# A change to a kernel

A Trainium2 kernel in Tile for eight cores. Each change is traced through the code before it is run; then its result is given, and at the end why.

## The inputs

From the reference program:

~~~python
kernel_name = 'mk_early_fusion_d1_tok_img768_r4_a8b857'
~~~

The reference program's inputs, by name, type and shape, before any split over the cores:

~~~text
x: bfloat16 [32, 224, 224, 3]
txt: bfloat16 [32, 77, 192]
L0_tok_W: bfloat16 [3840, 192]
L0_tok_b: bfloat16 [192]
L0_attn_ln_w: bfloat16 [192]
L0_attn_w_comp: bfloat16 [192, 128]
L0_attn_w_qkv: bfloat16 [128, 576]
L0_attn_w_reso: bfloat16 [128, 48]
L0_attn_qn_w: bfloat16 [16]
L0_attn_kn_w: bfloat16 [16]
L0_attn_w_outgate: bfloat16 [128, 192]
L0_attn_head_decay: bfloat16 [12]
L0_attn_temperature: bfloat16 [1]
L0_attn_w_proj: bfloat16 [192, 192]
L0_attn_memn_w: bfloat16 [192]
L0_attn_ffn_ln_w: bfloat16 [192]
L0_attn_w1: bfloat16 [192, 512]
L0_attn_w2: bfloat16 [192, 512]
L0_attn_w3: bfloat16 [512, 192]
L0_ffn_router_w: bfloat16 [8, 192]
L0_ffn_w1: bfloat16 [8, 192, 768]
L0_ffn_b1: bfloat16 [8, 768]
L0_ffn_w2: bfloat16 [8, 768, 192]
L0_ffn_b2: bfloat16 [8, 192]
~~~

## The kernel

This version passes the check below. Parts that the changes do not touch are left out, as marked.

~~~python
from contextlib import ExitStack, nullcontext
import numpy as np
import concourse.bass as bass
import concourse.tile as tile
from concourse import mybir
F32 = mybir.dt.float32
F16 = mybir.dt.float16
BF16 = mybir.dt.bfloat16
I32 = mybir.dt.int32
ALU = mybir.AluOpType
ACT = mybir.ActivationFunctionType
AX = mybir.AxisListType
ENG = mybir.EngineType
CORES = ("core_a", "core_b", "hbm")
BLOCKS = ((0, 1), (2, 3), (4, 5), (6, 7), (8,))
NB = len(BLOCKS)
ATTN_AT, ATTN_LEN = (0, 12, 35, 60, 85), (50, 60, 60, 60, 55)
MOE_AT, MOE_LEN = (50, 75, 102, 130, 160), (30, 30, 30, 32, 15)
NCOL = 1152
def input_shard_spec():
    return {
        "x": (CORES, None, None, None),
        "txt": (CORES, None, None),
    }
def _constants():
    p = np.arange(128)
    ident = np.eye(128)
    causal = (p[:, None] <= p[None, :]).astype(np.float64)
    block = causal * ((p[:, None] // 32) == (p[None, :] // 32))
    km = np.zeros((128, 4, 17))
    km[p, p // 32, :] = (p % 32 < 16)[:, None]
    c16 = np.concatenate([ident, causal, block, km.reshape(128, -1)], axis=1).astype(np.float16)
    pos = np.stack([p, 128 + p, 256 + p % 32], 1)
    inv = 1.0 / 10000.0 ** (np.arange(0, 16, 2) / 16.0)
    fr = pos[:, :, None] * inv[None, None, :]
    cos = np.concatenate([np.cos(fr), np.cos(fr)], -1)
    sin = np.concatenate([-np.sin(fr), np.sin(fr)], -1)
# ... lines 38 to 42 left out
def kernel(tc: tile.TileContext, ins: dict, outs: list) -> None:
    nc = tc.nc
    out = outs[0]
    V, A, G, PE = nc.vector, nc.scalar, nc.gpsimd, nc.tensor
    c16_np, c32_np = _constants()
    c16_d = nc.inline_tensor(c16_np, name="c16_tab")
    c32_d = nc.inline_tensor(c32_np, name="c32_tab")
    def bc(ap, axis, n):
        ap = ap.unsqueeze(axis)
        shape = list(ap.shape)
        shape[axis] = n
        return ap.to_broadcast(shape)
    with (
        tc.sbuf_pool(name="const", bufs=1) as cp,
        tc.sbuf_pool(name="big", bufs=1) as bp,
        tc.psum_pool(name="psa", bufs=3) as pa_pool,
        tc.psum_pool(name="psb", bufs=2) as pb_pool,
        tc.psum_pool(name="psd", bufs=1) as pd_pool,
        tc.psum_pool(name="psw", bufs=2) as pw_pool,
    ):
        def ps(dtype=F32, b=1):
            pool = pb_pool if b % 2 else pa_pool
            return pool.tile([128, 512 if dtype == F32 else 1024], dtype, name="ps_t", tag="ps")
        def ps2():
            return pw_pool.tile([128, 512], F32, name="pw_t", tag="pw")
        def psd():
            return pd_pool.tile([128, 512], F32, name="pd_t", tag="pd")
        stack = ExitStack()
        patch = ExitStack()
        xp_ = patch.enter_context(tc.sbuf_pool(name="patch", bufs=1))
        xs = xp_.tile([56, 2, 14, 384], BF16, name="xs")
        xv = ins["x"].rearrange("i (y t p) (g x) c -> (i y) t p g (x c)", y=14, t=2, g=14)
        xsv = xs[:].rearrange("q t g (p f) -> q t p g f", p=8)
        wraw = xp_.tile([128, 2, 15, 192], BF16, name="wraw")
        wv = ins["L0_tok_W"].rearrange("(t p k) d -> p t k d", t=2, p=128)
        txs = cp.tile([77, 4, 192], BF16, name="txs")
        c16 = cp.tile([128, c16_np.shape[1]], F16, name="c16")
        c32 = cp.tile([128, c32_np.shape[1]], F32, name="c32")
        wcb = cp.tile([96, 2, 128], BF16, name="wcb")
        wall = cp.tile([128, 816], BF16, name="wall")
        wpb = cp.tile([96, 2, 192], BF16, name="wpb")
        wfb = cp.tile([96, 2, 1024], BF16, name="wfb")
        w3b = cp.tile([128, 4, 192], BF16, name="w3b")
        rwb = cp.tile([8, 192], BF16, name="rwb")
        b2b = cp.tile([8, 192], BF16, name="b2b")
        m1a = bp.tile([128, 8, 768], BF16, name="m1a")
        m1b = bp.tile([128, 8, 768], BF16, name="m1b")
        m2 = bp.tile([128, 8, 6, 192], BF16, name="m2")
        nc.sync.dma_start(c16[:], c16_d[:])
        nc.scalar.dma_start(c32[:], c32_d[:])
        for p in range(8):
            (nc.sync, nc.scalar)[p % 2].dma_start(xsv[:, 0, p], xv[:, 0, p])
        nc.scalar.dma_start(wraw[:, 0], wv[:, 0])
        nc.scalar.dma_start(wraw[:, 1], wv[:, 1])
        for p in range(8):
            nc.sync.dma_start(xsv[:, 1, p], xv[:, 1, p])
        nc.sync.dma_start(txs[:], ins["txt"].rearrange("i t d -> t i d"))
        nc.sync.dma_start(wcb[:], ins["L0_attn_w_comp"].rearrange("(m p) n -> p m n", p=96))
        nc.sync.dma_start(wall[:, 0:576], ins["L0_attn_w_qkv"][:])
        nc.sync.dma_start(wall[:, 576:768], ins["L0_attn_w_outgate"][:])
        nc.sync.dma_start(wall[:, 768:816], ins["L0_attn_w_reso"][:])
        nc.sync.dma_start(wpb[:], ins["L0_attn_w_proj"].rearrange("(m p) n -> p m n", p=96))
        nc.sync.dma_start(wfb[:, :, 0:512], ins["L0_attn_w1"].rearrange("(m p) n -> p m n", p=96))
        nc.sync.dma_start(wfb[:, :, 512:1024], ins["L0_attn_w2"].rearrange("(m p) n -> p m n", p=96))
        nc.sync.dma_start(rwb[:], ins["L0_ffn_router_w"][:])
        nc.sync.dma_start(b2b[:], ins["L0_ffn_b2"][:])
        nc.sync.dma_start(w3b[:], ins["L0_attn_w3"].rearrange("(m p) n -> p m n", p=128))
        G.tensor_copy(m1a[0:1, 0, 0:1], xs[0:1, 1, 0, 336:337])
        G.tensor_copy(m1b[0:1, 0, 0:1], xs[0:1, 1, 0, 336:337])
        G.tensor_copy(m2[0:1, 0, 0, 0:1], xs[0:1, 1, 0, 336:337])
        V.memset(m1b[64:128].rearrange("p e f -> p (e f)").bitcast(F32), 0.0)
        nc.sync.dma_start(m1b[64:65], ins["L0_ffn_b1"][:].unsqueeze(0))
        nc.sync.dma_start(m1a[:], ins["L0_ffn_w1"][:, 0:128].rearrange("e p f -> p e f"))
        nc.sync.dma_start(m1b[0:64], ins["L0_ffn_w1"][:, 128:192].rearrange("e p f -> p e f"))
        for e in range(0, 8, 2):
            nc.sync.dma_start(m2[:, e:e + 2], ins["L0_ffn_w2"][e:e + 2].rearrange("e (j p) d -> p e j d", p=128))
        id16 = c16[:, 0:128]
        causal = c16[:, 128:256]
        blockm = c16[:, 256:384]
        kvm = c16[:, 384:384 + 68]
# ... lines 123 to 126 left out
        def vec2(name, src):
            t = cp.tile([96, 2], BF16, name=name + "_b")
            nc.gpsimd.dma_start(t[:], src.rearrange("(m p) -> p m", p=96), allow_slow_non_contiguous=True)
            f = cp.tile([96, 2], F32, name=name)
            G.tensor_copy(f[:], t[:])
            return f
# ... lines 133 to 136 left out
        def bvec(name, src, n):
            t = cp.tile([128, n], BF16, name=name + "_b")
            nc.gpsimd.dma_start(t[:], src.partition_broadcast(128))
            f = cp.tile([128, n], F32, name=name)
            G.tensor_copy(f[:], t[:])
            return f
# ... lines 143 to 146 left out
        idb = cp.tile([128, 128], BF16, name="idb")
        V.tensor_copy(idb[:], id16)
        dummy = psd()
        def warm(rhs, n):
            with tc.high_priority(offset=-100000):
                for _ in range(n):
                    PE.matmul(dummy[:, 0:rhs.shape[-1]], lhsT=id16, rhs=rhs, start=True, stop=True)
        warm(c16[:, 0:452], 22)
        def rsqrt(y, x, n):
            xi = x.bitcast(I32)
            t = wk.tile([128, 72], I32, name="rs_t", tag="rs_t")
            y0 = wk.tile([128, 72], I32, name="rs_y", tag="rs_y")
            u = wk.tile([128, 72], F32, name="rs_u", tag="rs_u")
# ... lines 160 to 169 left out
        fw, wL, wR, wG, cL, cR = (
            xp_.tile([128, 2, 3, 192], F16, name="w_" + n) for n in ("in", "l", "r", "g", "cl", "cr"))
        for t in range(2):
            W0, W1, W2, W3, W4 = (w5[:, t, k] for k in range(5))
            WP, WQ = (W1, W3) if t == 0 else (W2, W4)
            s12, s34, hp_ = (
                xp_.tile([128, 3, 192], F16, name="s%d" % n, tag="s%d" % n, bufs=2) for n in range(3))
# ... lines 177 to 187 left out
        xT = xp_.tile([128, 6, 14, 56], BF16, name="xT")
        for t in range(2):
            xg = xs[:, t].rearrange("q g (f c) -> q g c f", c=3)
            for c in range(3):
                pt = pw_pool.tile([128, 1024], BF16, name="pt", tag="pw")
# ... lines 193 to 197 left out
        hT = bp.tile([96, 2, NCOL], F16, name="hT")
# ... lines 199 to 203 left out
        started = set()
        def tmm(m, hf, oap, lhsT, rhs, last=False):
            st = (m, hf) not in started
            started.add((m, hf))
            PE.matmul(oap, lhsT=lhsT, rhs=rhs, start=st, stop=last, skip_group_check=True)
# ... lines 209 to 243 left out
        patch.close()
        wk = stack.enter_context(tc.sbuf_pool(name="work", bufs=2, reuse_waits="tile"))
        wqk = cp.tile([128, 384], BF16, name="wqk")
        G.tensor_copy(wqk[:].rearrange("p (s d h) -> p s h d", s=2, d=16),
                      wall[:, 0:384].rearrange("p (s h d) -> p s h d", s=2, h=12))
        wl = cp.tile([96, 2, 128], F16, name="wl")
        for m in range(2):
            V.tensor_scalar(wl[:, m], wcb[:, m], lnw[:, m:m + 1], 0.5, ALU.mult, ALU.mult)
        ones = cp.tile([96, 96], F16, name="ones")
        V.memset(ones[:], 1.0)
        pm = ps()
        for m in range(2):
            PE.matmul(pm[0:96, 0:128], lhsT=ones[:], rhs=wl[:, m], start=m == 0, stop=m == 1)
        wcc = cp.tile([96, 2, 128], F16, name="wcc")
        for m in range(2):
            V.scalar_tensor_tensor(wcc[:, m], pm[0:96, 0:128], -1.0 / 192.0, wl[:, m], ALU.mult, ALU.add)
        wp = cp.tile([96, 2, 192], F16, name="wp")
        wf = cp.tile([96, 2, 1024], F16, name="wf")
        for m in range(2):
            V.tensor_scalar(wp[:, m], wpb[:, m], memw[:, m:m + 1], 0.5, ALU.mult, ALU.mult)
            V.tensor_scalar(wf[:, m], wfb[:, m], ffw[:, m:m + 1], None, ALU.mult)
        rp = ps(BF16)
        PE.transpose(rp[:, 0:8], rwb[:, 0:128], idb[0:8, 0:8])
        PE.transpose(rp[0:64, 8:16], rwb[:, 128:192], idb[0:8, 0:8])
        rT = cp.tile([128, 2, 8], BF16, name="rT")
        V.tensor_copy(rT[:, 0], rp[:, 0:8])
        V.tensor_copy(rT[0:64, 1], rp[0:64, 8:16])
        ctab = cp.tile([128, 3, 2, 16, 12], F16, name="ctab")
        stab = cp.tile([128, 3, 2, 16, 12], F16, name="stab")
        for j, w in enumerate((qw, kw)):
            cw = cp.tile([128, 3, 16], F16, name="cw%d" % j)
            sw = cp.tile([128, 3, 16], F16, name="sw%d" % j)
            G.tensor_tensor(cw[:], cosv, bc(w[:], 1, 3), ALU.mult)
            G.tensor_tensor(sw[:, :, 0:8], sinv[:, :, 0:8], bc(w[:, 8:16], 1, 3), ALU.mult)
            G.tensor_tensor(sw[:, :, 8:16], sinv[:, :, 8:16], bc(w[:, 0:8], 1, 3), ALU.mult)
            G.tensor_copy(ctab[:, :, j], bc(cw[:], 3, 12))
            G.tensor_copy(stab[:, :, j], bc(sw[:], 3, 12))
        dk = cp.tile([128, 12], F32, name="dk")
        A.activation(dk[:], hdec[:], ACT.Tanh, scale=0.5)
        V.tensor_scalar(dk[:], dk[:], 0.325, 0.625, ALU.mult, ALU.add)
        V.tensor_scalar(dk[:], dk[:], 1e-5, 0.999, ALU.max, ALU.min)
        dtt = cp.tile([128, 12], F32, name="dtt")
        V.tensor_scalar(dtt[:], dk[:], -1.0, 1.0, ALU.mult, ALU.add)
        lnd = cp.tile([128, 12], F32, name="lnd")
        A.activation(lnd[:], dk[:], ACT.Ln)
        dtab = cp.tile([128, 3, 24], F32, name="dtab")
        for j in range(3):
            A.activation(dtab[:, j, 0:12], lnd[:], ACT.Exp, scale=posv[:, j:j + 1])
        dtmp = cp.tile([128, 3, 12], F32, name="dtmp")
        V.tensor_scalar(dtmp[:], dtab[:, :, 0:12], 1e-8, None, ALU.add)
        V.reciprocal(dtmp[:], dtmp[:])
        V.tensor_tensor(dtab[:, :, 12:24], dtmp[:], bc(dtt[:], 1, 3), ALU.mult)
        dtb = cp.tile([128, 3, 24], BF16, name="dtb")
        V.tensor_copy(dtb[:], dtab[:])
        yTa = bp.tile([128, NCOL], F16, name="yTa")
        yTb = bp.tile([128, NCOL], F16, name="yTb")
        with tc.high_priority(offset=-1000):
            G.memset(yTb[64:128, :], 0.0)
            G.memset(yTb[64:65, :], 1.0)
        kv = bp.tile([128, 4, 2, 3, 68], BF16, name="kv")
        accs = bp.tile([128, 9, 192], F32, name="accs")
        wes = bp.tile([128, 9, 8], F32, name="wes")
        qd = bp.tile([128, 9, 24, 32], BF16, name="qd")
        vg = bp.tile([128, 9, 12, 17], F16, name="vg")
        with tc.high_priority(offset=-1000):
            G.memset(qd[:, :, :, 16:32], 0.0)
            G.memset(vg[:, :, :, 16:17], 1.0)
        res = bp.tile([128, 9, 192], BF16, name="res")
        mhalf = cp.tile([128, 8], F32, name="mhalf")
        G.memset(mhalf[:], -0.5)
        def attn(b):
            ts = BLOCKS[b]
            TB = len(ts)
            i0 = ts[0]
            ib = slice(i0, i0 + TB)
            pb_ = slice(2, 3) if i0 == 8 else slice(0, 2)
            bcol = 128 * i0
            hx = wk.tile([128, TB, 192], F16, name="hx", tag="hx")
            hp = ps(F16, b)
            for j in range(TB):
                for m in range(2):
                    PE.transpose(hp[:, 192 * j + 96 * m:192 * j + 96 * m + 96],
                                 hT[:, m, bcol + 128 * j:bcol + 128 * j + 128], id16[0:96, 0:96])
            A.copy(hx[:].rearrange("p t d -> p (t d)"), hp[:, 0:192 * TB])
            zp = ps(b=b)
            for j in range(TB):
                for m in range(2):
                    PE.matmul(zp[:, 128 * j:128 * j + 128], lhsT=hT[:, m, bcol + 128 * j:bcol + 128 * j + 128],
                              rhs=wcc[:, m], start=m == 0, stop=m == 1, skip_group_check=True)
            st = wk.tile([128, TB, 2], F32, name="st", tag="st")
            for j in range(TB):
                s6 = wk.tile([128, 6], F32, name="s6", tag="s6", bufs=4)
                V.bn_stats(s6[:], hx[:, j])
                V.bn_aggr(st[:, j], s6[:])
            rx = wk.tile([128, 2, TB], F32, name="rx", tag="rx")
            rs = wk.tile([128, 2, TB], F32, name="rs", tag="rs")
            G.tensor_scalar(rx[:, 1], st[:, :, 1], 1.0 + 1e-6, 1e-11, ALU.mult, ALU.add)
            G.tensor_scalar(rx[:, 0], st[:, :, 1], 1e-5, None, ALU.add)
            G.tensor_tensor(rs[:], rx[:], mhalf[:, 0:2 * TB].rearrange("p (a t) -> p a t", a=2), ALU.pow)
            zh = wk.tile([128, TB, 128], F16, name="zh", tag="zh")
            V.tensor_tensor(zh[:], zp[:, 0:128 * TB].rearrange("p (t d) -> p t d", t=TB), bc(rs[:, 1], 2, 128), ALU.mult)
            tz = wk.tile([128, TB, 128], F16, name="tz", tag="tz")
            A.activation(tz[:], zh[:], ACT.Tanh)
            lat = wk.tile([128, TB, 128], F16, name="lat", tag="lat")
            V.scalar_tensor_tensor(lat[:], tz[:], 1.0, zh[:], ALU.add, ALU.mult)
            xa = wk.tile([128, TB, 192], F16, name="xa", tag="xa")
            for j in range(TB):
                G.tensor_scalar(xa[:, j], hx[:, j], st[:, j, 0:1], rs[:, 0, j:j + 1], ALU.subtract, ALU.mult)
            G.tensor_tensor(accs[:, ib], hx[:], xa[:], ALU.add)
            yield
            lp = ps(F16, b)
            for j in range(TB):
                PE.transpose(lp[:, 128 * j:128 * j + 128], lat[:, j], id16)
            latT = wk.tile([128, 128 * TB], F16, name="latT", tag="latT")
            A.copy(latT[:], lp[:, 0:128 * TB])
            qk = wk.tile([128, TB, 2, 16, 12], F16, name="qk", tag="qk", bufs=1)
            ssq = wk.tile([128, TB, 24], F32, name="ssq", tag="ssq")
            tg = wk.tile([128, TB, 240], F16, name="tg", tag="tg")
            sog = wk.tile([128, TB, 192], F16, name="sog", tag="sog")
            vt = wk.tile([128, TB, 192], F16, name="vt", tag="vt")
            for j in range(TB):
                lj = latT[:, 128 * j:128 * j + 128]
                q_ps = ps(b=b)
                PE.matmul(q_ps[:, 0:384], lhsT=lj, rhs=wqk[:], start=True, stop=True)
                sq = wk.tile([128, 2, 16, 12], F32, name="sq", tag="sq")
                A.activation(sq[:].rearrange("p s d h -> p (s d h)"), q_ps[:, 0:384], ACT.Square, scale=0.25)
                A.copy(qk[:, j].rearrange("p s d h -> p (s d h)"), q_ps[:, 0:384])
                V.tensor_reduce(ssq[:, j].rearrange("p (s h) -> p s h", s=2), sq[:].rearrange("p s d h -> p s h d"), AX.X,
                                ALU.add)
                v_ps = ps(b=b)
                PE.matmul(v_ps[:, 0:432], lhsT=lj, rhs=wall[:, 384:816], start=True, stop=True)
                A.activation(tg[:, j], v_ps[:, 192:432], ACT.Tanh, scale=0.5)
                A.copy(vt[:, j], v_ps[:, 0:192])
                V.scalar_tensor_tensor(sog[:, j], tg[:, j, 0:192], 1.0, v_ps[:, 192:384], ALU.add, ALU.mult)
                yield
            rq = wk.tile([128, TB * 24], F16, name="rq", tag="rq")
            V.tensor_scalar(ssq[:], ssq[:], 1e-6, None, ALU.add)
            rsqrt(rq[:], ssq[:].rearrange("p t h -> p (t h)"), 24 * TB)
            th = tg[:, :, 192:240].rearrange("p t (h c) -> p t h c", c=4)
            dph = wk.tile([128, TB, 12], F32, name="dph", tag="dph")
            a0 = wk.tile([128, TB, 12], F32, name="a0", tag="a0")
            a1 = wk.tile([128, TB, 12], F32, name="a1", tag="a1")
            gate = wk.tile([128, TB, 12], F32, name="gate", tag="gate")
            G.tensor_tensor(dph[:], th[:, :, :, 1], th[:, :, :, 3], ALU.subtract)
            G.tensor_scalar(a0[:], th[:, :, :, 0], 0.5, 0.5, ALU.mult, ALU.add)
            G.tensor_scalar(a1[:], th[:, :, :, 2], 0.5, 0.5, ALU.mult, ALU.add)
            G.tensor_tensor(a0[:], a0[:], a1[:], ALU.mult)
            qn = wk.tile([128, 2 * TB, 16, 12], F16, name="qn", tag="qn")
            q4 = qk[:].rearrange("p t s d h -> p (t s) d h")
            V.tensor_tensor(qn[:], q4, bc(rq[:].rearrange("p (s h) -> p s h", h=12), 2, 16), ALU.mult)
            t1 = wk.tile([128, 2 * TB, 16, 12], F16, name="t1", tag="t1")
            t2 = wk.tile([128, 2 * TB, 16, 12], F16, name="t2", tag="t2")
# ... lines 396 to 422 left out
            on = wk.tile([128, TB, 192], F16, name="on", tag="on")
            so = wk.tile([128, TB], F32, name="so", tag="so")
            yield
            for j, i in enumerate(ts):
# ... lines 427 to 432 left out
                qT = wk.tile([128, 3, 128], BF16, name="qT", tag="qT")
                kT = wk.tile([128, 3, 128], BF16, name="kT", tag="kT")
                A.copy(qT[:].rearrange("p c t -> p (c t)"), tq[:, 0:384])
                V.tensor_copy(kT[:].rearrange("p c t -> p (c t)"), tk[:, 0:384])
                S = wk.tile([128, 4, 3, 128], BF16, name="S", tag="S")
# ... lines 438 to 470 left out
                if i < 8:
# ... lines 472 to 474 left out
                    for n, s in enumerate(srcs):
                        for c in range(3):
                            PE.matmul(kp[:, 68 * c:68 * c + 68],
                                      lhsT=qd[:, s, 12 + 4 * c:16 + 4 * c].rearrange("p h d -> p (h d)"),
                                      rhs=vg[:, s, 4 * c:4 * c + 4].rearrange("p h d -> p (h d)"),
                                      start=n == 0 and c == 0, stop=n == len(srcs) - 1, skip_group_check=True)
                    V.tensor_tensor(kv[:, im, half], kp[:, 0:204].rearrange("p (c n) -> p c n", c=3),
                                    bc(kvm, 1, 3), ALU.mult)
                o3 = op[:, 0:204].rearrange("p (h e) -> p h e", e=17)
                den = wk.tile([128, 12], F32, name="den", tag="den")
                V.tensor_scalar(den[:], o3[:, :, 16], 1e-5, None, ALU.max)
                V.reciprocal(den[:], den[:])
                V.tensor_tensor(on[:, j].rearrange("p (h e) -> p h e", e=16), o3[:, :, 0:16], bc(den[:], 2, 16), ALU.mult)
                junk = wk.tile([128, 192], F16, name="junk", tag="junk")
                A.activation(junk[:], on[:, j], ACT.Square, scale=float(192.0 ** -0.5), accum_out=so[:, j:j + 1])
                yield
            ro = wk.tile([128, TB], F32, name="ro", tag="ro")
            G.tensor_scalar(so[:], so[:], 1e-6, None, ALU.add)
            G.tensor_tensor(ro[:], so[:], mhalf[:, 0:TB], ALU.pow)
            ot = ps(F16, b)
            for j in range(TB):
                for m in range(2):
                    PE.transpose(ot[0:96, 128 * (TB * m + j):128 * (TB * m + j) + 128], on[:, j, 96 * m:96 * m + 96], id16)
            oT = wk.tile([96, 2, 128 * TB], F16, name="oT", tag="oT")
            A.copy(oT[:].rearrange("p m t -> p (m t)"), ot[0:96, 0:256 * TB])
            x1 = wk.tile([128, TB, 192], F32, name="x1", tag="x1", bufs=1)
            so2 = wk.tile([128, TB], F32, name="so2", tag="so2")
            for j, i in enumerate(ts):
                ap_ = ps(b=b)
                for m in range(2):
                    PE.matmul(ap_[:, 0:192], lhsT=oT[:, m, 128 * j:128 * j + 128], rhs=wp[:, m], start=m == 0, stop=m == 1)
                at = wk.tile([128, 192], F32, name="at", tag="at")
                V.scalar_tensor_tensor(at[:], ap_[:, 0:192], ro[:, j:j + 1], sog[:, j], ALU.mult, ALU.mult)
                V.tensor_tensor(x1[:, j], at[:], xa[:, j], ALU.add)
                G.tensor_tensor(accs[:, i], at[:], accs[:, i], ALU.add)
                junk2 = wk.tile([128, 192], F16, name="junk2", tag="junk")
                A.activation(junk2[:], x1[:, j], ACT.Square, scale=float(192.0 ** -0.5), accum_out=so2[:, j:j + 1])
            yield
            ro2 = wk.tile([128, TB], F32, name="ro2", tag="ro2")
            G.tensor_scalar(so2[:], so2[:], 1e-6, None, ALU.add)
            G.tensor_tensor(ro2[:], so2[:], mhalf[:, 0:TB], ALU.pow)
            xn = wk.tile([128, TB, 192], F16, name="xn", tag="xn")
            for j in range(TB):
                V.tensor_scalar(xn[:, j], x1[:, j], ro2[:, j:j + 1], None, ALU.mult)
            xt = ps(F16, b)
            for j in range(TB):
                for m in range(2):
                    PE.transpose(xt[0:96, 128 * (TB * m + j):128 * (TB * m + j) + 128], xn[:, j, 96 * m:96 * m + 96], id16)
            xnT = wk.tile([96, 2, 128 * TB], F16, name="xnT", tag="xnT")
            A.copy(xnT[:].rearrange("p m t -> p (m t)"), xt[0:96, 0:256 * TB])
            yield
            nt = 128 * TB
            gT = wk.tile([128, 4, nt], F16, name="gT", tag="gT", bufs=1)
            for fc in range(4):
                pa, pb = ps(b=b), ps(b=b)
                for m in range(2):
                    PE.matmul(pa[:, 0:nt], lhsT=wf[:, m, 128 * fc:128 * fc + 128], rhs=xnT[:, m],
# ... lines 532 to 535 left out
                sa = wk.tile([128, nt], F16, name="sa", tag="sa")
                A.activation(sa[:], pa[:, 0:nt], ACT.Tanh, scale=0.5)
                V.scalar_tensor_tensor(sa[:], sa[:], 1.0, pa[:, 0:nt], ALU.add, ALU.mult)
                V.tensor_tensor(gT[:, fc], pb[:, 0:nt], sa[:], ALU.mult)
                yield
            mv = wk.tile([128, TB, 2], F32, name="mv", tag="mv")
            for j, i in enumerate(ts):
                fp = ps(b=b)
                for fc in range(4):
                    PE.matmul(fp[:, 0:192], lhsT=gT[:, fc, 128 * j:128 * j + 128], rhs=w3b[:, fc],
                              start=fc == 0, stop=fc == 3)
                V.scalar_tensor_tensor(accs[:, i], fp[:, 0:192], 0.5, accs[:, i], ALU.mult, ALU.add)
                s6 = wk.tile([128, 6], F32, name="s6b", tag="s6", bufs=4)
                V.bn_stats(s6[:], accs[:, i])
                V.bn_aggr(mv[:, j], s6[:])
            yield
            rv = wk.tile([128, TB], F32, name="rv", tag="rv")
            G.tensor_scalar(rv[:], mv[:, :, 1], 1e-5, None, ALU.add)
            G.tensor_tensor(rv[:], rv[:], mhalf[:, 0:TB], ALU.pow)
            y = wk.tile([128, TB, 192], F16, name="y", tag="y")
            for j, i in enumerate(ts):
                V.tensor_scalar(y[:, j], accs[:, i], mv[:, j, 0:1], rv[:, j:j + 1], ALU.subtract, ALU.mult)
            bs = slice(bcol, bcol + nt)
            yp = ps(F16, b)
            for j in range(TB):
                PE.transpose(yp[:, 128 * j:128 * j + 128], y[:, j, 0:128], id16)
                PE.transpose(yp[0:64, nt + 128 * j:nt + 128 * j + 128], y[:, j, 128:192], id16)
            V.tensor_copy(yTa[:, bs], yp[:, 0:nt])
            A.copy(yTb[0:64, bs], yp[0:64, nt:2 * nt])
            yield
            lg = ps(b=b)
            for j in range(TB):
                cs = slice(bcol + 128 * j, bcol + 128 * j + 128)
                PE.matmul(lg[:, 8 * j:8 * j + 8], lhsT=yTa[:, cs], rhs=rT[:, 0], start=True, stop=False,
                          skip_group_check=True)
                PE.matmul(lg[:, 8 * j:8 * j + 8], lhsT=yTb[0:64, cs], rhs=rT[0:64, 1], start=False, stop=True,
                          skip_group_check=True)
            ls = wk.tile([128, TB, 8], F32, name="ls", tag="ls")
            mx = wk.tile([128, TB, 8], F32, name="mx", tag="mx")
            V.tensor_copy(ls[:].rearrange("p t e -> p (t e)"), lg[:, 0:8 * TB])
            for j in range(TB):
                V.max(mx[:, j], ls[:, j])
            nb = wk.tile([128, TB], F32, name="nb", tag="nb")
            tw = wk.tile([128, TB, 8], F32, name="tw", tag="tw")
            V.tensor_tensor(nb[:], mx[:, :, 0], mx[:, :, 1], ALU.add)
            V.scalar_tensor_tensor(tw[:], ls[:], 2.0, bc(nb[:], 2, 8), ALU.mult, ALU.subtract)
            A.activation(tw[:], tw[:], ACT.Tanh, scale=0.5)
            ge = wk.tile([128, TB, 8], F32, name="ge", tag="ge")
            V.tensor_tensor(ge[:], ls[:], bc(mx[:, :, 1], 2, 8), ALU.is_ge)
            V.tensor_scalar(tw[:], tw[:], 0.5, 0.5, ALU.mult, ALU.add)
            w8 = wes[:, ib]
            V.tensor_tensor(w8, tw[:], ge[:], ALU.mult)
            w16 = wk.tile([128, TB, 8], F16, name="w16", tag="w16")
            V.tensor_copy(w16[:], w8)
            wt = ps(F16, b)
            for j in range(TB):
                PE.transpose(wt[0:8, 128 * j:128 * j + 128], w16[:, j], id16)
            wT = wk.tile([8, nt], F16, name="wT", tag="wT")
            A.copy(wT[:], wt[0:8, 0:nt])
            for j, i in enumerate(ts):
                bpm = ps(b=b)
                PE.matmul(bpm[:, 0:192], lhsT=wT[:, 128 * j:128 * j + 128], rhs=b2b[:], start=True, stop=True)
                bw = wk.tile([128, 192], F32, name="bw", tag="at")
                A.copy(bw[:], bpm[:, 0:192])
                G.tensor_tensor(accs[:, i], bw[:], accs[:, i], ALU.add)
            yield
        def moe(b):
            ts = BLOCKS[b]
            nt = 128 * len(ts)
            bs = slice(128 * ts[0], 128 * ts[0] + nt)
            hh = {}
            def up(e, k):
                if k == 0:
                    hh[e] = wk.tile([128, 6, nt], BF16, name="hh", tag="hh")
                w = ps2()
                for s in range(2):
                    fs = slice(256 * k + 128 * s, 256 * k + 128 * s + 128)
                    wo = w[:, nt * s:nt * s + nt]
                    PE.matmul(wo, lhsT=m1a[:, e, fs], rhs=yTa[:, bs], start=True, stop=False, skip_group_check=True)
                    PE.matmul(wo, lhsT=m1b[:, e, fs], rhs=yTb[:, bs], start=False, stop=True, skip_group_check=True)
                A.activation(hh[e][:, 2 * k:2 * k + 2].rearrange("p s t -> p (s t)"), w[:, 0:2 * nt], ACT.Gelu)
            def down(e, j):
                i = ts[j]
                dp = psd()
                for f in range(6):
                    PE.matmul(dp[:, 0:192], lhsT=hh[e][:, f, 128 * j:128 * j + 128], rhs=m2[:, e, f],
                              start=f == 0, stop=f == 5)
                dst = accs[:, i] if e < 7 else res[:, i]
                V.scalar_tensor_tensor(dst, dp[:, 0:192], wes[:, i, e:e + 1], accs[:, i], ALU.mult, ALU.add)
            for k in range(3):
                up(0, k)
                yield
            for e in range(8):
                for k in range(3):
                    if e < 7:
                        up(e + 1, k)
                    if k < len(ts):
                        down(e, k)
                    yield
        groups = [list(range(8))]
        ov = out.rearrange("(r i) t d -> t r i d", i=4)
        def finish(b):
            ts = BLOCKS[b]
            n = len(ts)
            ev = wk.tile([128, 8, n * 192], BF16, name="ev", tag="ev", bufs=1)
            with tc.collective(replica_groups=groups, shared_outs=[ev[:]], sems=1) as cc:
                (recv,) = cc.sems
                inc = cc.remote_dma_broadcast_einops(
                    ev[:], res[:, ts[0]:ts[0] + n].rearrange("p t d -> p (t d)"), remote_sem=recv,
                    repeat="R p f -> S p R f")
                cc.wait_inc(recv, inc, acquire=[ev[:]])
            for j, i in enumerate(ts):
                if i < 8:
                    im, half = divmod(i, 2)
                    nc.sync.dma_start(ov[128 * half:128 * half + 128, :, im], ev[:, :, 192 * j:192 * j + 192])
                else:
                    for im in range(4):
                        (nc.sync, nc.scalar)[im % 2].dma_start(ov[256:273, :, im], ev[32 * im:32 * im + 17, :, 192 * j:192 * j + 192])
        plan = []
        for b in range(NB):
            plan.append((ATTN_AT[b], 0, b, attn(b), ATTN_LEN[b] / 22.0))
            plan.append((MOE_AT[b], 1, b, moe(b), MOE_LEN[b] / 27.0))
        while plan:
            plan.sort(key=lambda q: q[:3])
            t, kind, b, gen, dt = plan.pop(0)
            with tc.high_priority(offset=2000) if (kind, b) == (0, 0) else nullcontext():
                step = next(gen, "end")
            if step == "end":
                if kind == 1:
                    finish(b)
                continue
            plan.append((t + dt, kind, b, gen, dt))
        stack.close()
~~~

## The check

Each version is built for the chip and then run in the instruction-level simulator with its race detector on. The run must end, and the outputs must be finite and agree with the reference within bounds. A version can fail by a data race, a semaphore race, a deadlock, NaN or inf, wrong values, a read of memory that it has not written, or a refusal by the build. The simulator fills memory that was never written with NaN and refuses most reads of bytes that still belong to an earlier tile. Tile gives a tile its slot at its first write; tiles of one tag take their slots in the order in which the code first writes them, while other ready work may be reordered; a deadlock over slots is found when the kernel is built.

## Change 1, to the kernel above

~~~diff
--- before.py
+++ after.py
@@ -15,7 +15,13 @@
 BLOCKS = ((0, 1), (2, 3), (4, 5), (6, 7), (8,))
 NB = len(BLOCKS)
 ATTN_AT, ATTN_LEN = (0, 12, 35, 60, 85), (50, 60, 60, 60, 55)
-MOE_AT, MOE_LEN = (50, 75, 102, 130, 160), (30, 30, 30, 32, 15)
+MOE_AT, MOE_LEN = {0: 50, 1: 75, 4: 150}, {0: 30, 1: 30, 4: 15}
+SPARSE = (2, 3)
+SPARSE_AT, SPARSE_LEN = 122, 50
+T0 = BLOCKS[SPARSE[0]][0]
+NS = sum(len(BLOCKS[b]) for b in SPARSE)
+NSLOT = (2 * 128 * NS - 8) // 128 + 8
+ROW = 260
 NCOL = 1152
 def input_shard_spec():
     return {
@@ -55,6 +61,7 @@
     with (
         tc.sbuf_pool(name="const", bufs=1) as cp,
         tc.sbuf_pool(name="big", bufs=1) as bp,
+        tc.tile_pool(name="dram", bufs=1, space=bass.MemoryType.DRAM) as dp_,
         tc.psum_pool(name="psa", bufs=3) as pa_pool,
         tc.psum_pool(name="psb", bufs=2) as pb_pool,
         tc.psum_pool(name="psd", bufs=1) as pd_pool,
@@ -309,6 +316,33 @@
             G.memset(qd[:, :, :, 16:32], 0.0)
             G.memset(vg[:, :, :, 16:17], 1.0)
         res = bp.tile([128, 9, 192], BF16, name="res")
+        yr = bp.tile([128, NS, 2, ROW], F16, name="yr")
+        ybuf = dp_.tile([(8 * NS + 1) * 128, ROW], F16, name="ybuf")
+        obuf = dp_.tile([NS * 256, 192], F32, name="obuf")
+        empty = bp.tile([128, ROW], F16, name="empty")
+        iota8 = cp.tile([128, 8], F32, name="iota8")
+        first8 = cp.tile([128, 8], F32, name="first8")
+        thr = cp.tile([1, 8, NS], F32, name="thr")
+        slots = cp.tile([1, NSLOT], F32, name="slots")
+        ones128 = cp.tile([128, 128], F16, name="ones128")
+        macc = cp.tile([128, NS + 1, 8], F16, name="macc")
+        iti = cp.tile([128, 64], I32, name="iti")
+        with tc.high_priority(offset=-2000):
+            G.memset(yr[:, :, :, 192:193], 1.0)
+            G.memset(yr[:, :, :, 193:256], 0.0)
+            G.iota(yr[:, :, :, 258:260].bitcast(I32), [[256, NS], [1, 2], [1, 1]], base=0, channel_multiplier=2)
+            G.memset(empty[:, 0:258], 0.0)
+            G.iota(empty[:, 258:260].bitcast(I32), [[1, 1]], base=1 << 20, channel_multiplier=0)
+            G.iota(iti[:, 0:8], [[1, 8]], base=0, channel_multiplier=0)
+            G.tensor_copy(iota8[:], iti[:, 0:8])
+            G.tensor_scalar(first8[:], iota8[:], 128.0 * NS, -1.0, ALU.mult, ALU.add)
+            G.iota(iti[0:1, 8:8 + NS], [[128, NS]], base=0, channel_multiplier=0)
+            G.tensor_copy(thr[:], bc(iti[0:1, 8:8 + NS], 1, 8))
+            G.iota(iti[0:1, 24:24 + NSLOT], [[1, NSLOT]], base=0, channel_multiplier=0)
+            G.tensor_copy(slots[:], iti[0:1, 24:24 + NSLOT])
+            G.memset(ones128[:], 1.0)
+            G.memset(macc[:, 0], 0.0)
+            nc.sync.dma_start(ybuf[:].rearrange("(n p) c -> p n c", p=128), bc(empty[:], 1, 8 * NS + 1))
         mhalf = cp.tile([128, 8], F32, name="mhalf")
         G.memset(mhalf[:], -0.5)
         def attn(b):
@@ -552,9 +586,16 @@
             rv = wk.tile([128, TB], F32, name="rv", tag="rv")
             G.tensor_scalar(rv[:], mv[:, :, 1], 1e-5, None, ALU.add)
             G.tensor_tensor(rv[:], rv[:], mhalf[:, 0:TB], ALU.pow)
-            y = wk.tile([128, TB, 192], F16, name="y", tag="y")
+            sparse = b in SPARSE
+            if sparse:
+                js = slice(i0 - T0, i0 - T0 + TB)
+                y = yr[:, js, 0]
+            else:
+                y = wk.tile([128, TB, 192], F16, name="y", tag="y")
             for j, i in enumerate(ts):
-                V.tensor_scalar(y[:, j], accs[:, i], mv[:, j, 0:1], rv[:, j:j + 1], ALU.subtract, ALU.mult)
+                V.tensor_scalar(y[:, j, 0:192], accs[:, i], mv[:, j, 0:1], rv[:, j:j + 1], ALU.subtract, ALU.mult)
+            if sparse:
+                G.tensor_copy(yr[:, js, 1, 0:192], yr[:, js, 0, 0:192])
             bs = slice(bcol, bcol + nt)
             yp = ps(F16, b)
             for j in range(TB):
@@ -575,16 +616,58 @@
             V.tensor_copy(ls[:].rearrange("p t e -> p (t e)"), lg[:, 0:8 * TB])
             for j in range(TB):
                 V.max(mx[:, j], ls[:, j])
-            nb = wk.tile([128, TB], F32, name="nb", tag="nb")
-            tw = wk.tile([128, TB, 8], F32, name="tw", tag="tw")
-            V.tensor_tensor(nb[:], mx[:, :, 0], mx[:, :, 1], ALU.add)
-            V.scalar_tensor_tensor(tw[:], ls[:], 2.0, bc(nb[:], 2, 8), ALU.mult, ALU.subtract)
-            A.activation(tw[:], tw[:], ACT.Tanh, scale=0.5)
-            ge = wk.tile([128, TB, 8], F32, name="ge", tag="ge")
-            V.tensor_tensor(ge[:], ls[:], bc(mx[:, :, 1], 2, 8), ALU.is_ge)
-            V.tensor_scalar(tw[:], tw[:], 0.5, 0.5, ALU.mult, ALU.add)
             w8 = wes[:, ib]
-            V.tensor_tensor(w8, tw[:], ge[:], ALU.mult)
+            if not sparse:
+                nb = wk.tile([128, TB], F32, name="nb", tag="nb")
+                tw = wk.tile([128, TB, 8], F32, name="tw", tag="tw")
+                V.tensor_tensor(nb[:], mx[:, :, 0], mx[:, :, 1], ALU.add)
+                V.scalar_tensor_tensor(tw[:], ls[:], 2.0, bc(nb[:], 2, 8), ALU.mult, ALU.subtract)
+                A.activation(tw[:], tw[:], ACT.Tanh, scale=0.5)
+                ge = wk.tile([128, TB, 8], F32, name="ge", tag="ge")
+                V.tensor_tensor(ge[:], ls[:], bc(mx[:, :, 1], 2, 8), ALU.is_ge)
+                V.tensor_scalar(tw[:], tw[:], 0.5, 0.5, ALU.mult, ALU.add)
+                V.tensor_tensor(w8, tw[:], ge[:], ALU.mult)
+            else:
+                ix = wk.tile([128, TB, 8], mybir.dt.uint32, name="ix", tag="ix")
+                for j in range(TB):
+                    V.max_index(ix[:, j], mx[:, j], ls[:, j])
+                ixf = wk.tile([128, TB, 2], F32, name="ixf", tag="ixf")
+                V.tensor_copy(ixf[:], ix[:, :, 0:2])
+                hot = wk.tile([128, TB, 2, 8], F32, name="hot", tag="hot")
+                V.tensor_tensor(hot[:].rearrange("p t k e -> p (t k) e"), bc(iota8[:], 1, 2 * TB),
+                                bc(ixf[:].rearrange("p t k -> p (t k)"), 2, 8), ALU.is_equal)
+                both = wk.tile([128, TB, 8], F16, name="both", tag="both")
+                V.tensor_tensor(both[:], hot[:, :, 0], hot[:, :, 1], ALU.add)
+                rk = ps(b=b)
+                for j in range(TB):
+                    n = i0 - T0 + j
+                    V.tensor_tensor(macc[:, n + 1], macc[:, n], both[:, j], ALU.add)
+                    PE.matmul(rk[:, 8 * j:8 * j + 8], lhsT=causal, rhs=both[:, j], start=True, stop=False,
+                              skip_group_check=True)
+                    PE.matmul(rk[:, 8 * j:8 * j + 8], lhsT=ones128[:], rhs=macc[:, n], start=False, stop=True,
+                              skip_group_check=True)
+                off = wk.tile([128, TB, 8], F32, name="off", tag="off")
+                V.tensor_tensor(off[:], rk[:, 0:8 * TB].rearrange("p (t e) -> p t e", t=TB), bc(first8[:], 1, TB), ALU.add)
+                hoff = wk.tile([128, TB, 2, 8], F32, name="hoff", tag="hoff")
+                V.tensor_tensor(hoff[:], hot[:], bc(off[:], 2, 2), ALU.mult)
+                rowf = wk.tile([128, TB * 2], F32, name="rowf", tag="rowf")
+                V.tensor_reduce(rowf[:], hoff[:].rearrange("p t k e -> p (t k) e"), AX.X, ALU.add)
+                rowi = wk.tile([128, TB * 2], mybir.dt.uint32, name="rowi", tag="rowi")
+                V.tensor_copy(rowi[:], rowf[:])
+                dm = wk.tile([128, TB, 1], F32, name="dm", tag="dm")
+                V.tensor_tensor(dm[:], mx[:, :, 0:1], mx[:, :, 1:2], ALU.subtract)
+                A.activation(dm[:], dm[:], ACT.Tanh, scale=0.5)
+                wv_ = [yr[:, js, k, 256:258].bitcast(F32) for k in range(2)]
+                for k in range(2):
+                    V.tensor_scalar(wv_[k], dm[:], 0.5 - k, 0.5, ALU.mult, ALU.add)
+                for j in range(TB):
+                    for k in range(2):
+                        G.indirect_dma_start(ybuf[:], bass.IndirectOffsetOnAxis(rowi[:, 2 * j + k:2 * j + k + 1], 0),
+                                             yr[:, i0 - T0 + j, k], None)
+                w2_ = wk.tile([128, TB, 8], F32, name="w2_", tag="w2_")
+                G.tensor_tensor(w2_[:], hot[:, :, 1], wv_[1].to_broadcast([128, TB, 8]), ALU.mult)
+                G.tensor_tensor(w8, hot[:, :, 0], wv_[0].to_broadcast([128, TB, 8]), ALU.mult)
+                G.tensor_tensor(w8, w8, w2_[:], ALU.add)
             w16 = wk.tile([128, TB, 8], F16, name="w16", tag="w16")
             V.tensor_copy(w16[:], w8)
             wt = ps(F16, b)
@@ -632,6 +715,82 @@
                     if k < len(ts):
                         down(e, k)
                     yield
+        def experts():
+            cn = ps(b=1)
+            PE.matmul(cn[0:1, 0:8], lhsT=ones128[:, 0:1], rhs=macc[:, NS], start=True, stop=True)
+            full = wk.tile([1, 8, NS], F32, name="full", tag="full", bufs=1)
+            V.tensor_tensor(full[:], bc(cn[0:1, 0:8], 2, NS), thr[:], ALU.is_gt)
+            nt_ = wk.tile([1, 3, 8], F32, name="nt_", tag="nt_", bufs=1)
+            V.tensor_reduce(nt_[:, 0], full[:], AX.X, ALU.add)
+            V.tensor_tensor_scan(nt_[:, 1], iota8[0:1], nt_[:, 0], 0.0, ALU.bypass, ALU.add)
+            V.tensor_scalar(nt_[:, 2], nt_[:, 0], -1.0, float(NS), ALU.mult, ALU.add)
+            past = wk.tile([1, 2, NSLOT, 8], F32, name="past", tag="past", bufs=1)
+            V.tensor_tensor(past[:, 0], bc(slots[:], 2, 8), bc(nt_[:, 1], 1, NSLOT), ALU.is_ge)
+            V.tensor_tensor(past[:, 1], past[:, 0], bc(nt_[:, 2], 1, NSLOT), ALU.mult)
+            where = wk.tile([1, 2, NSLOT], F32, name="where", tag="where", bufs=1)
+            V.tensor_reduce(where[:].rearrange("p a s -> p (a s)"), past[:].rearrange("p a s e -> p (a s) e"), AX.X, ALU.add)
+            V.tensor_tensor(where[:, 1], where[:, 1], slots[:], ALU.add)
+            V.tensor_scalar(where[:, 0], where[:, 0], 7.0, None, ALU.min)
+            V.tensor_scalar(where[:, 1], where[:, 1], 8.0 * NS, None, ALU.min)
+            wi = wk.tile([1, 2, NSLOT], I32, name="wi", tag="wi", bufs=1)
+            V.tensor_copy(wi[:], where[:])
+            yb3 = ybuf[:].rearrange("(n p) c -> n p c", p=128)
+            st_ = {}
+            def load(s):
+                yg = wk.tile([128, ROW], F16, name="yg", tag="yg", bufs=5)
+                r = nc.sync.value_load(wi[0:1, 1, s:s + 1], min_val=0, max_val=8 * NS)
+                nc.sync.dma_start(yg[:], yb3[bass.ds(r, 1)].rearrange("o p c -> (o p) c"))
+                st_[s] = [yg]
+            def up(s, hf):
+                if hf == 0:
+                    yg = st_[s][0]
+                    tp_ = ps(F16, 1)
+                    for m in range(2):
+                        PE.transpose(tp_[:, 128 * m:128 * m + 128], yg[:, 128 * m:128 * m + 128], id16)
+                    yt = wk.tile([128, 2, 128], F16, name="yt", tag="yt")
+                    V.tensor_copy(yt[:].rearrange("p m t -> p (m t)"), tp_[:, 0:256])
+                    h_ = wk.tile([128, 6, 128], BF16, name="hs", tag="hs")
+                    e = nc.tensor.value_load(wi[0:1, 0, s:s + 1], min_val=0, max_val=7)
+                    st_[s] += [yt, h_, e]
+                yg, yt, h_, e = st_[s]
+                w = ps2()
+                for c in range(3):
+                    fs = slice(384 * hf + 128 * c, 384 * hf + 128 * c + 128)
+                    wo = w[:, 128 * c:128 * c + 128]
+                    for m, mt in enumerate((m1a, m1b)):
+                        PE.matmul(wo, lhsT=mt[:, bass.ds(e, 1), fs].rearrange("p o f -> p (o f)"), rhs=yt[:, m],
+                                  start=m == 0, stop=m == 1, skip_group_check=True)
+                A.activation(h_[:, 3 * hf:3 * hf + 3].rearrange("p s t -> p (s t)"), w[:, 0:384], ACT.Gelu)
+            def down(s):
+                yg, yt, h_, e = st_.pop(s)
+                dp = psd()
+                for f in range(6):
+                    PE.matmul(dp[:, 0:192], lhsT=h_[:, f],
+                              rhs=m2[:, bass.ds(e, 1), f].rearrange("p o d -> p (o d)"), start=f == 0, stop=f == 5)
+                og = wk.tile([128, 192], F32, name="og", tag="og", bufs=3)
+                V.tensor_scalar(og[:], dp[:, 0:192], yg[:, 256:258].bitcast(F32), None, ALU.mult)
+                G.indirect_dma_start(obuf[:], bass.IndirectOffsetOnAxis(yg[:, 258:260].bitcast(mybir.dt.uint32), 0),
+                                     og[:], None, bounds_check=NS * 256 - 1, oob_is_err=False)
+            for s in range(3):
+                load(s)
+            yield
+            for s in range(NSLOT + 1):
+                if s + 3 < NSLOT:
+                    load(s + 3)
+                for hf in range(2):
+                    if s < NSLOT:
+                        up(s, hf)
+                    if hf == 0 and s > 0:
+                        down(s - 1)
+                    yield
+            ob = wk.tile([128, NS, 2, 192], F32, name="ob", tag="ob", bufs=1)
+            obv = obuf[:].rearrange("(j p k) d -> p j k d", p=128, k=2)
+            for j in range(NS):
+                (nc.sync, nc.scalar)[j % 2].dma_start(ob[:, j], obv[:, j])
+            for j in range(NS):
+                V.tensor_tensor(ob[:, j, 0], ob[:, j, 0], ob[:, j, 1], ALU.add)
+                V.tensor_tensor(res[:, T0 + j], ob[:, j, 0], accs[:, T0 + j], ALU.add)
+            yield
         groups = [list(range(8))]
         ov = out.rearrange("(r i) t d -> t r i d", i=4)
         def finish(b):
@@ -653,16 +812,18 @@
                         (nc.sync, nc.scalar)[im % 2].dma_start(ov[256:273, :, im], ev[32 * im:32 * im + 17, :, 192 * j:192 * j + 192])
         plan = []
         for b in range(NB):
-            plan.append((ATTN_AT[b], 0, b, attn(b), ATTN_LEN[b] / 22.0))
-            plan.append((MOE_AT[b], 1, b, moe(b), MOE_LEN[b] / 27.0))
+            plan.append((ATTN_AT[b], 0, (), attn(b), ATTN_LEN[b] / 22.0, -b))
+            if b not in SPARSE:
+                plan.append((MOE_AT[b], 1, (b,), moe(b), MOE_LEN[b] / 27.0, 1))
+        plan.append((SPARSE_AT, 1, SPARSE, experts(), SPARSE_LEN / (2.0 * NSLOT + 4), 1))
         while plan:
             plan.sort(key=lambda q: q[:3])
-            t, kind, b, gen, dt = plan.pop(0)
-            with tc.high_priority(offset=2000) if (kind, b) == (0, 0) else nullcontext():
+            t, kind, done, gen, dt, pr = plan.pop(0)
+            with tc.high_priority(offset=2000) if pr == 0 else nullcontext():
                 step = next(gen, "end")
             if step == "end":
-                if kind == 1:
+                for b in done:
                     finish(b)
                 continue
-            plan.append((t + dt, kind, b, gen, dt))
+            plan.append((t + dt, kind, done, gen, dt, pr))
         stack.close()
~~~

### Trace

1. The diff in order.
 - Constants: `SPARSE = (2, 3)`, so `T0 = 4`, `NS = 4`, `NSLOT = 1016 // 128 + 8 = 15`, `ROW = 260`.
 - A DRAM pool is added.
 - New tiles: `yr`, `ybuf`, `obuf`, `empty`, `iota8`, `first8`, `thr`, `slots`, `ones128`, `macc`, `iti`, all but `obuf` given first contents by GpSimd and one sync DMA.
 - `attn`: for sparse blocks `y` becomes a view of `yr`, copied into copy 1.
 - Router: top-two one-hot, rank matmuls in `rk`, row numbers, scatters to `ybuf`, new `wes`.
 - `experts()`: slot table, register loads, up/down matmuls with dynamic expert, scatter to `obuf`, gather to `res`.
 - Plan: tuples carry `done` and `pr`.

2. Are all bytes of `yr` written before a scatter reads them? A row holds 260 halves. Columns 0:192 come from `V.tensor_scalar(y[:, j, 0:192]...)` for k=0 and the GpSimd copy for k=1. Column 192 is 1, 193:256 are 0, 256:258 are the weight through `wv_[k]`, and 258:260 are the iota. The sum is complete. Byte 516 is divisible by 4 and the row pitch is 520 bytes, so both 32-bit views are aligned.

3. Row numbers. `causal` as `lhsT` sums p <= m, an inclusive rank, and `ones128` with `macc[:, n]` adds the counts of earlier tiles. First trip: n=0, `macc[:, 0]` is zero from the memset. Last: n=3, `macc[:, 4]` holds the totals per partition, at most 4, exact in F16. `first8` is 512e - 1, so the first token of expert e gets 512e and the last possible gets 512e + 511. The top row is 4095, and `ybuf` has 33 * 128 = 4224 rows. A token's two experts differ, so no destination repeats inside or across scatters.

4. Does the second `start=True` in `rk` spoil the first group? For j=1 it clears the written-bits of the bank, but the j=0 group has already had both matmuls, in program order on the tensor engine. The Trainium skill's PSUM page says bits are cleared and data stays. The same covers the three column groups of `w` in `up`, whose 384 columns fit one bank.

5. Slot table by hand, with counts (200, 0, 128, ...). `full` gives 2, 0, 1 tiles, since 128 > 128 is false for the second tile. `nt_[:, 1]` is meant as the running end: 2, 2, 3. For s=2, experts 0 and 1 are past, so expert 2; place = 2 + (4-2) + (4-0) = 8 = 4*2. For s beyond the total, place = s + 32 - total >= 32, clipped to 32, the spare block that stays empty; the expert is clipped to 7. The largest number of tiles is 7 + 8 = 15, equal to `NSLOT`.

6. Is the running end really a running sum? `V.tensor_tensor_scan(nt_[:, 1], iota8[0:1], nt_[:, 0], 0.0, ALU.bypass, ALU.add)` needs `bypass` to hand on the state and not `iota8`. Were `iota8` handed on, ends would be e + nt[e], some tiles would be skipped and `obuf` rows would stay unwritten. The Trainium skill does not say which operand passes; the printed lines leave this open. It remains the chief doubt.

7. `empty` rows: columns 0:258 zero, index 1 << 20. In `down`, weight 0 gives zeros and `bounds_check=1023, oob_is_err=False` drops the row. Live rows carry 256j + 2p + k from the iota, matching `"(j p k) d"`. The 1024 rows of `obuf` are each written exactly once, so `ob` reads only written rows.

8. The scatter writes `ybuf` after the filling DMA, and `load` reads after all scatters. These are DRAM tiles, so the tracked write and read orders become semaphore waits; program order must put attn(3) before `experts()`. Block 0 bounds the attention steps: MoE 0 starts at 50, the time of step 22, and already depended on that order. Step 22 of block 3 falls at 60 + 22 * 60/22 = 120, before `SPARSE_AT` 122.

9. Could tags lock? At slot s, `load(s + 3)` comes before `down(s - 1)`, so `yg` for s-1, s, s+1, s+2, s+3 are live: five, against `bufs=5`. The first writer needing an old slot waits for `down(s-2)`, already emitted. `hs` holds s and s-1 with two buffers; `yt` of s-1 is finished by then. `dp` uses the single `pd` slot and is drained by `og` each time. `cn` and `tp_` take `psb`, which attn(4) (even) does not use.

10. Operand legality. `yg[:, 128:256]` transposes to y's last 64 columns, the one, and zeros, fitting `m1b` whose row 64 is the bias. F16 moving against BF16 stationary occurs in `moe` too, and each is a non-fp32 type that goes through the array at one element per cell. `full`, `off` and `og` each take one PSUM tensor. GpSimd touches no PSUM in the new lines. `wv_[k]` and `yg[:, 256:258].bitcast(F32)` are `[128, 1]`-style scalars or broadcasts in SBUF. Register offsets select only a free dimension of `m1a`, `m1b`, `m2`; the loaded ranges 0..7 and 0..32 are within bounds.

11. Could the halves of a weight look like NaN when `yr` is moved as F16? The low half of an fp32 weight may have all exponent bits set. The only F16 readers of columns 256:260 are copying DMAs with the same type; the transposes stop at column 256. A copy keeps the bytes, so no arithmetic meets them. Whether a check inspects copied halves cannot be read here.

12. Weights: tanh((m1-m2)/2) times 0.5 plus 0.5 and its complement are the two-way softmax of the earlier form. `w8` still feeds the `b2b` bias into `accs`, and `res` adds both expert parts to `accs` afterwards. The values agree.

13. Space. New permanent bytes are about 5.6 KB; work tiles (`ob` 6144, `yg` about 2720, `og` 2304, `hs` 3072, `yt` 1024, `past` 960, small ones) about 17 KB. The visible rest is near 176 KB against 208 KB; hidden tiles prevent an exact total, and the visible slack is over 9 KB.

14. Plan: `pr` is `-b`, so only attn(0) gets the raised priority, as before. The experts yield 1 + 32 + 1 = 34 times, matching `2 * NSLOT + 4`. Block 4 ends at 165, before 172, so `finish(4)` precedes `finish(2)`; the order is static, hence equal on all cores, and `ev` reuse stays covered by its tracked accesses and `acquire`.

15. Weighing: no fault is established. The riskiest new access is the read of `obuf`, closed by fifteen slots covering every row and the iota index. The scan's bypass is the doubt that lowers the forecast; a failure there would show as unwritten `obuf` rows or wrong values. The forecast is a pass.

Verdict before the run: it passes the check (chance of passing: 64 in 100).

### Result

The version produced NaN or inf.

~~~text
concourse.bass_interp.WorkerFailure: Worker process crashed during simulation: 6 (exit code 1), 8 (exit code 1)
Worker 6 raised bass_rust.NonfiniteError: yr_590 has 4 nan elements, 0.01201923076923077%
(The other workers' errors are in this exception's `raised`, and on stderr.)
~~~

## Trying a fix

Step 11 raised this: 4 nan elements at 0.01201923% means 33280 = 128 * 260, one `yr[:, i0 - T0 + j, k]` scatter source read as F16. The weight's low half must stay finite; rounding to F16 before `wv_` guarantees that for `yg` too.

~~~diff
--- before.py
+++ after.py
@@ -659,6 +659,8 @@
                 A.activation(dm[:], dm[:], ACT.Tanh, scale=0.5)
                 wv_ = [yr[:, js, k, 256:258].bitcast(F32) for k in range(2)]
+                wh = wk.tile([128, 2, TB, 1], F16, name="wh", tag="wh")
                 for k in range(2):
-                    V.tensor_scalar(wv_[k], dm[:], 0.5 - k, 0.5, ALU.mult, ALU.add)
+                    V.tensor_scalar(wh[:, k], dm[:], 0.5 - k, 0.5, ALU.mult, ALU.add)
+                    V.tensor_copy(wv_[k], wh[:, k])
                 for j in range(TB):
                     for k in range(2):
~~~

An F16 value widened to fp32 has its low 13 bits zero, so the low half cannot have all five exponent bits set; the high half of a weight up to 1 cannot either. Index halves, at most 1023 or 16, are finite. `wh` takes few bytes, and the rounding is that of `w16`. The main risk is a hidden second fault: the meaning of `bypass` in the scan, or a wait around the DRAM tiles. Chance of passing: 70 in 100.

The patched version produced NaN or inf.

~~~text
concourse.bass_interp.WorkerFailure: Worker process crashed during simulation: 7 (exit code 1)
Worker 7 raised bass_rust.NonfiniteError: obuf_592 has 9024 nan elements, 18.359375%
~~~

### A second try, on top of the first

The weight fault is gone; another that it hid now shows. 9024 nan elements at 18.359375% means 49152 = 128 * 2 * 192, one `obv[:, j]` read, with 9024 / 192 = 47 rows that no scatter wrote. Step 6's doubt fits. In the scan, `op0` takes `iota8` and the running state, and `ALU.bypass` likely hands on its first operand, so each end is e + nt[e]. With tile counts 2, 1, 1, the ends are 2, 2, 3 instead of 2, 3, 4: slot 2 counts experts 0 and 1 as past, takes expert 2, and expert 1's block is never loaded. The new scan line sets this off. A repair must carry the state: a multiply by ones does so, and `nt_[:, 2]`, rewritten on the next line, can hold them.

~~~diff
--- before.py
+++ after.py
@@ -725,5 +725,6 @@
             nt_ = wk.tile([1, 3, 8], F32, name="nt_", tag="nt_", bufs=1)
             V.tensor_reduce(nt_[:, 0], full[:], AX.X, ALU.add)
-            V.tensor_tensor_scan(nt_[:, 1], iota8[0:1], nt_[:, 0], 0.0, ALU.bypass, ALU.add)
+            V.memset(nt_[:, 2], 1.0)
+            V.tensor_tensor_scan(nt_[:, 1], nt_[:, 2], nt_[:, 0], 0.0, ALU.mult, ALU.add)
             V.tensor_scalar(nt_[:, 2], nt_[:, 0], -1.0, float(NS), ALU.mult, ALU.add)
             past = wk.tile([1, 2, NSLOT, 8], F32, name="past", tag="past", bufs=1)
~~~

The state becomes 1 * state + nt[e], the running end of step 5, so every expert's tiles are visited and the fifteen slots cover all 1024 rows of `obuf`. No space is added, and the three accesses to `nt_` are ordered by tracking. The remaining risk is that the missing rows come from elsewhere, or that wrong values or a race appear after this read; the exact match with step 6's doubt outweighs it. Chance of passing: 83 in 100.

The patched version passed the check.

The run confirms both patches together, and the runs in turn show one fault behind the other; the patched version was not run on a chip. Which operand `ALU.bypass` hands on is not shown, only that carrying the state cures the missing rows. The F16 rounding leaves the bytes clear of F16 NaN patterns and gives up precision in the expert weights, though the copies were sound before it. The sparse path stays whole.

## Why change 1 failed

Two faults stood in the change. The first is one of type. The low half of a float32 weight is mantissa bits, and 2046 of 65536 patterns are F16 NaN, about 4 in 128 rows if evenly spread. The check treats a NaN in a DMA's source, read through a float view, as an error even where the DMA only copies it. In the printed code before the change no float32 field lay inside an F16 row.

The second is in the slot table. A running sum needs the previous state to reach the add. A scan whose first operation hands on its data operand adds `iota8` instead, and the table then passes over blocks that hold tokens. Their `obuf` rows are never scattered, and in the simulator these float32 rows, never written, read as NaN. The kernel before the change ran dense experts and had neither the table nor `obuf`.

On a chip the first is a plain byte copy, and only the checker objects.

The trace in hindsight. Step 11 stood on the right place and let go. It wrote that the low half "may have all exponent bits set", then closed with "Whether a check inspects copied halves cannot be read here." It did not count how often that happens, though the check lists "NaN or inf" among the failures. The scatter's read of `yr` through an F16 view, with no bitcast, while `.bitcast(F32)` wrote into it was the printed sign. Step 15 then said "no fault is established" and dropped this doubt.

Step 6 named the scan and worked out the wrong ends, and step 15 foresaw "unwritten `obuf` rows"; the second run showed them. Yet step 7 stated without that condition that the 1024 rows of `obuf` "are each written exactly once", and step 15 called the read of `obuf` "closed by fifteen slots covering every row". Both are false while the ends are wrong. The forecast of a pass set that doubt too low. Step 8's order and the counts of steps 3, 5 and 9 hold, step 5's on the condition that the end is a running sum, which the patched version supplies.

To carry over. When a change packs float32 or integer fields into a half-precision row that a DMA moves, count how often a stray half reads as NaN, and see whether the dtype of the view through which the DMA reads the row lets the checker see it. Where a sum rests on an operation whose passed operand is in doubt, write it with operations that leave no doubt.
